# First group norm's per-channel statistics moved from VectorE bn_stats to ScalarE accumulating activations, with a new strip schedule, new semaphores and a rebalanced split of depthwise taps

A Trainium2 kernel in raw Bass, reviewed for correctness before it was run.

## The reference

~~~python
import numpy as np
import jax
import jax.numpy as jnp
def _softmax(x, axis=-1):
    return jax.nn.softmax(x, axis=axis)
def _gelu(x):
    return jax.nn.gelu(x, approximate=True)
def _silu(x):
    return jax.nn.silu(x)
def _sigmoid(x):
    return jax.nn.sigmoid(x)
def _layernorm(x, axis=-1, eps=1e-5):
    m = jnp.mean(x, axis=axis, keepdims=True)
    v = jnp.var(x, axis=axis, keepdims=True)
    return (x - m) / jnp.sqrt(v + eps)
def _scatter_add(tgt, idx, src, axis=0):
    return tgt.at[idx].add(src)
def _segment_sum(src, seg, n):
    return jax.ops.segment_sum(src, seg, n)
kernel_name = 'mk_conv_preact_d2_conv_nchw64_3ab5a7'
def setup_inputs(seed: int = 0):
    np.random.seed(seed)
    _w = jnp.asarray
    def _rec_inputs():
        import jax
        import jax.numpy as jnp
        _gk = jax.random.key(seed)
        x = -0.0002091 + 1 * jax.random.normal(jax.random.fold_in(_gk, 1), (32, 64, 112, 112), jnp.float32)
        return x
    x = _rec_inputs()
    def _L0_conv_setup():
        import jax, jax.numpy as jnp
        import numpy as np
        STRIDE = 1
        PADDING = 1
        key = jax.random.key(seed)
        k1, k2 = jax.random.split(key)
        inp = jax.random.normal(k1, (32, 64, 112, 112), dtype=jnp.float32)
        fan_out = 64 * 3 * 3
        weight = jax.random.normal(k2, (64, 64, 3, 3), dtype=jnp.float32) * jnp.sqrt(2.0 / fan_out)
        alpha = jnp.ones((64, 1, 1, 1), dtype=jnp.float32)
        return {'input': inp, 'weight': weight, 'alpha': alpha}
    _L0_conv_all = _L0_conv_setup()
    _L0_conv_in = {k: v for k, v in _L0_conv_all.items() if k in ('weight', 'alpha', )}
    del _L0_conv_all
    def _L1_conv_setup():
        import jax, jax.numpy as jnp
        from jax import lax
        import numpy as np
        B, DIM, HF, H, W, P = (4, 64, 128, 256, 256, 8)
        key = jax.random.key(seed)
        k0, k1, k2, k3, k4 = jax.random.split(key, 5)
        C2 = 2 * HF
        x = jax.random.normal(k0, (B, DIM, H, W), dtype=jnp.float32)
        w_in = jax.random.normal(k1, (C2, DIM), dtype=jnp.float32) * 0.05
        w_dw = jax.random.normal(k2, (C2, 1, 3, 3), dtype=jnp.float32) * 0.1
        fft_filt = 1.0 + 0.1 * jax.random.normal(k3, (C2, 1, 1, P, P // 2 + 1), dtype=jnp.float32)
        w_out = jax.random.normal(k4, (DIM, HF), dtype=jnp.float32) * 0.05
        return {'x': x, 'w_in': w_in, 'w_dw': w_dw, 'fft_filt': fft_filt, 'w_out': w_out}
    _L1_conv_all = _L1_conv_setup()
    _L1_conv_in = {k: v for k, v in _L1_conv_all.items() if k in ('w_in', 'w_dw', 'fft_filt', 'w_out', )}
    del _L1_conv_all
    return {
        "x": x,
        "L0_conv_weight": _L0_conv_in["weight"],
        "L0_conv_alpha": _L0_conv_in["alpha"],
        "L1_conv_w_in": _L1_conv_in["w_in"],
        "L1_conv_w_dw": _L1_conv_in["w_dw"],
        "L1_conv_fft_filt": _L1_conv_in["fft_filt"],
        "L1_conv_w_out": _L1_conv_in["w_out"],
    }
def reference(x, L0_conv_weight, L0_conv_alpha, L1_conv_w_in, L1_conv_w_dw, L1_conv_fft_filt, L1_conv_w_out):
    import jax
    import jax.numpy as jnp
    def _L0_conv_ref(input, weight, alpha):
        import jax, jax.numpy as jnp
        import numpy as np
        STRIDE = 1
        PADDING = 1
        sign = jnp.where(weight >= 0, 1.0, -1.0).astype(weight.dtype)
        binary_weight = sign * alpha
        bw = jax.lax.stop_gradient(binary_weight - weight) + weight
        out = jax.lax.conv_general_dilated(input, bw, window_strides=(STRIDE, STRIDE), padding=((PADDING, PADDING), (PADDING, PADDING)), dimension_numbers=('NCHW', 'OIHW', 'NCHW'))
        return out
    def _L1_conv_ref(x, w_in, w_dw, fft_filt, w_out):
        import jax, jax.numpy as jnp
        from jax import lax
        import numpy as np
        B, DIM, HF, H, W, P = (4, 64, 128, 256, 256, 8)
        h = jnp.einsum('oc,bchw->bohw', w_in, x)
        b, c, hh, ww = h.shape
        hp = h.reshape(b, c, hh // P, P, ww // P, P).transpose(0, 1, 2, 4, 3, 5)
        f = jnp.fft.rfft2(hp.astype(jnp.float32)) * fft_filt
        hp = jnp.fft.irfft2(f, s=(P, P))
        h = hp.transpose(0, 1, 2, 4, 3, 5).reshape(b, c, hh, ww)
        h = lax.conv_general_dilated(h, w_dw, (1, 1), 'SAME', feature_group_count=c, dimension_numbers=('NCHW', 'OIHW', 'NCHW'))
        x1, x2 = jnp.split(h, 2, axis=1)
        g = jax.nn.gelu(x1, approximate=False) * x2
        return jnp.einsum('oc,bchw->bohw', w_out, g)
    def _gn(v, G=32, eps=1e-5):
        B_, C_, H_, W_ = v.shape
        g = v.reshape(B_, G, C_ // G, H_, W_)
        m = jnp.mean(g, axis=(2, 3, 4), keepdims=True)
        s = jnp.var(g, axis=(2, 3, 4), keepdims=True)
        return ((g - m) / jnp.sqrt(s + eps)).reshape(v.shape)
    def _ln_c(v, eps=1e-6):
        m = jnp.mean(v, axis=1, keepdims=True)
        s = jnp.var(v, axis=1, keepdims=True)
        return (v - m) / jnp.sqrt(s + eps)
    def _ln_t(v, eps=1e-5):
        m = jnp.mean(v, axis=-1, keepdims=True)
        s = jnp.var(v, axis=-1, keepdims=True)
        return (v - m) / jnp.sqrt(s + eps)
    def _to_tokens(v):
        B_, C_, H_, W_ = v.shape
        return v.reshape(B_, C_, H_ * W_).transpose(0, 2, 1)
    def _from_tokens(t, like):
        B_, C_, H_, W_ = like.shape
        return t.transpose(0, 2, 1).reshape(B_, C_, H_, W_)
    x = x + _L0_conv_ref(_gn(x), L0_conv_weight, L0_conv_alpha)
    x = x + _L1_conv_ref(_gn(x), L1_conv_w_in, L1_conv_w_dw, L1_conv_fft_filt, L1_conv_w_out)
    return x
_drawn_inputs = setup_inputs
def setup_inputs(seed=0):
    import zlib
    import numpy as np
    out = dict(_drawn_inputs(seed))
    spreads = {'L0_conv_alpha': (1.0, 0.2)}
    factors = {'L1_conv_w_in': 8.0, 'L1_conv_w_dw': 8.0, 'L1_conv_fft_filt': 8.0, 'L1_conv_w_out': 8.0}
    for name, (base, spread) in spreads.items():
        noise = np.random.default_rng([zlib.crc32(name.encode()), seed]).standard_normal(out[name].shape)
        drawn = base * np.exp(spread * noise) if base else spread * noise
        out[name] = jnp.asarray(drawn.astype(out[name].dtype))
    for name, factor in factors.items():
        out[name] = (out[name] * factor).astype(out[name].dtype)
    return out
~~~

## The kernel before

This version passed the check below.

Parts that the change does not touch are left out, as marked.

~~~python
import numpy as np
import concourse.bass as bass
from concourse import mybir
from contextlib import ExitStack
F32 = mybir.dt.float32
F16 = mybir.dt.float16
ACT = mybir.ActivationFunctionType
ALU = mybir.AluOpType
AX = mybir.AxisListType
P = 8
C = 64
C2 = 256
HC = 128
ROWS = P
BW = 2 * P
BPX = P * BW
GN_EPS = 1e-5
RING_STRIPS = 4
ALL_TAPS = [(dy, dx) for dy in (-1, 0, 1) for dx in (-1, 0, 1)]
PE_TAPS = [[(0, 0), (0, -1), (0, 1), (-1, 0), (-1, -1)], [(0, 0), (0, -1), (0, 1)]]
def patch_basis():
    r, s = np.meshgrid(np.arange(P), np.arange(P), indexing="ij")
# ... lines 23 to 50 left out
def build(nc, x, conv_w, alpha, w_in, w_dw, filt, w_out, forward, inverse, pick, pair, apart, identity, out):
    B, _, H, W = x.shape
    STRIPS = H // ROWS
    NBLK = W // BW
    NPX = ROWS * W
    TILE = NPX // 2
    HALF_ROWS = ROWS // 2
    PITCH = W + 2
    RING = RING_STRIPS * ROWS
    NF = P * (P // 2 + 1)
    IMG = H * W
# ... lines 62 to 64 left out
    with ctx:
        def sb(name, shape, dt=F32):
            return ctx.enter_context(nc.sbuf_tensor(name, shape, dt))
        def sem(name):
            return ctx.enter_context(nc.semaphore(name))
# ... lines 70 to 80 left out
        wdw_16 = sb("wdw_16", [HC, 2, 9], F16)
        wdw_hi = sb("wdw_hi", [HC, 2, 9])
        wdw_lo = sb("wdw_lo", [HC, 2, 9])
        filt_sb = sb("filt_sb", [NF, C2])
        wout_sb = sb("wout_sb", [HC, C])
        craw = sb("craw", [128, 9, C])
        cge = sb("cge", [128, 9, C])
        csign = sb("csign", [128, 4, 3, 128], F16)
        mult = sb("mult", [BPX, C2])
        N_PE = max(len(k) for k in PE_TAPS)
        diag_hi = sb("diag_hi", [HC, 2, N_PE, HC], F16)
        diag_lo = sb("diag_lo", [HC, 2, N_PE, HC], F16)
        X = sb("X", [128, H, W])
        S = sb("S", [128, H + 2, PITCH], F16)
        n32 = sb("n32", [128, N32_BUFS, ROWS, W])
        bnx = sb("bnx", [128, 2 * STRIPS, 6])
        mvx = sb("mvx", [128, 2])
        groupx = sb("groupx", [128, 3])
        varx = sb("varx", [128, 1])
        vex = sb("vex", [128, 1])
        rstdx = sb("rstdx", [128, 1])
        nbx = sb("nbx", [128, 1])
        bn = sb("bn", [128, 2 * STRIPS, 6])
        mv = sb("mv", [128, 2])
        m_half = sb("m_half", [128, 1])
        group1 = sb("group1", [128, 3])
        var1 = sb("var1", [128, 1])
        ve1 = sb("ve1", [128, 1])
        rstd1 = sb("rstd1", [128, 1])
        nb1 = sb("nb1", [128, 1])
        xn = sb("xn", [128, NBLK, ROWS, BW])
# ... lines 112 to 116 left out
        h16 = sb("h16", [HC, 2, 2, RING, PITCH], F16)
        gel = sb("gel", [HC, NPX])
        g = sb("g", [HC, NPX])
        o = sb("o", [128, 2, NPX])
        PS = ctx.enter_context(nc.psum_tensor("PS", [128, 8, 512], F32))
        bank = [PS[:, i, :] for i in range(8)]
        def banks(a, n):
            return PS[:, a:a + 2, :].rearrange("p a b -> p (a b)")[:, 0:n]
        dma_const = sem("dma_const")
        dma_conv = sem("dma_conv")
        dma_x = [sem(f"dma_x{part}") for part in range(4)]
        dma_out = [sem("dma_out0"), sem("dma_out1")]
        pool_zero = sem("pool_zero")
# ... lines 130 to 135 left out
        pool_o = sem("pool_o")
        dve_prep = sem("dve_prep")
        dve_csign = sem("dve_csign")
        dve_sq = sem("dve_sq")
        pe_mult = sem("pe_mult")
        pe_statx = sem("pe_statx")
        pe_stat1 = sem("pe_stat1")
        pe_conv = sem("pe_conv")
        pe_xT = sem("pe_xT")
        pe_xf = sem("pe_xf")
        pe_hf = sem("pe_hf")
        pe_h = sem("pe_h")
        pe_dwA = sem("pe_dwA")
        pe_dwB = sem("pe_dwB")
        pe_out = sem("pe_out")
        act_statx = sem("act_statx")
        act_hi = sem("act_hi")
        act_xn = sem("act_xn")
        act_xT = sem("act_xT")
        act_xf = sem("act_xf")
        act_h = sem("act_h")
        act_h16 = sem("act_h16")
        act_gel = sem("act_gel")
        act_g = sem("act_g")
        act_o = sem("act_o")
        dve_bnx = sem("dve_bnx")
        dve_statx = sem("dve_statx")
        dve_conv = sem("dve_conv")
        dve_bn = sem("dve_bn")
        dve_stat1 = sem("dve_stat1")
        dve_tap = sem("dve_tap")
        dve_hf = sem("dve_hf")
        N_CONST = 12
        BACK, DW, OUT = 1, 3, 4
        def spread_over(counts):
            steps, j = {}, 0
            for t, n in counts:
                steps[t] = list(range(j, j + n))
                j += n
            assert j == STRIPS
            return steps
        STAT_STEPS = spread_over([(1, 3), (2, 3), (3, 3), (4, 2), (5, 3)])
        NORM_STEPS = spread_over([(7, 2), (8, 2), (9, 3), (10, 3), (11, 3), (12, 1)])
        CONV_STEPS = spread_over([(8, 1), (9, 2), (10, 3), (11, 3), (12, 3), (13, 2)])
        GROUP_STEP = 6
        LOADS = [(0, 0, 3), (0, 3, 11), (2, 11, 13), (3, 13, 14)]
        CONV_BANK = [0, 1, 7]
        HF_AFTER = 2
        def item(b, t, lag, prev, front):
            if t >= lag:
                return (b, t - lag, 0) if front else None
            return (b - 1, t - lag + STRIPS, 1) if prev else None
        def tap_pieces(s, dy):
            rows = [i for i in range(ROWS) if 0 <= s * ROWS + i + dy < H]
            if len(rows) == ROWS:
                return [(0, ROWS)]
            return [(rows[0], HALF_ROWS), (HALF_ROWS, rows[-1] + 1)]
        def pe_taps(s, half):
            return PE_TAPS[half] if half or (s + DW) % STRIPS in STAT_STEPS else PE_TAPS[half][:-1]
        def dve_taps(s, half):
            return [tap for tap in ALL_TAPS if tap not in pe_taps(s, half)]
        TAP_OPS = [[sum(len(tap_pieces(s, dy)) for dy, _ in dve_taps(s, half)) for half in range(2)]
                   for s in range(STRIPS)]
        TAPS_IMG = sum(map(sum, TAP_OPS))
        def tap_base(s, half):
            return sum(map(sum, TAP_OPS[:s])) + (TAP_OPS[s][0] if half else 0)
        def slot(parity, s):
            return (parity * STRIPS + s) % RING_STRIPS
        block = ctx.enter_context(nc.Block())
        @block.sync
        def _(sp):
            def load_x(b, parity, part):
                rows = slice(LOADS[part][1] * ROWS, LOADS[part][2] * ROWS)
                sp.dma_start(X[parity * C:(parity + 1) * C, rows, :].rearrange("p a b -> p (a b)"),
                             x[b, :, rows, :].rearrange("c a b -> c (a b)")).then_inc(dma_x[part], 16)
            for dst, src in ((c_fwd, forward), (c_inv, inverse), (c_pick, pick), (c_pair, pair), (c_apart, apart), (c_id, identity),
                             (filt_sb, filt), (wout_sb, w_out)):
                sp.dma_start(dst[:], src).then_inc(dma_const, 16)
            for part in range(len(LOADS)):
                load_x(0, 0, part)
            sp.dma_start(wdw_sb[:], w_dw.rearrange("(a c) t -> c a t", a=2)).then_inc(dma_const, 16)
            sp.dma_start(win_sb[0:C], w_in).then_inc(dma_const, 16)
            sp.dma_start(win_sb[C:128], w_in).then_inc(dma_const, 16)
            sp.dma_start(alpha_sb[0:C], alpha).then_inc(dma_const, 16)
            sp.dma_start(craw[0:C], conv_w).then_inc(dma_conv, 16)
            sp.dma_start(craw[C:128], conv_w).then_inc(dma_conv, 16)
            sp.dma_start(alpha_sb[C:128], alpha).then_inc(dma_conv, 16)
            def image(b, parity, prev, front, more):
                for t in range(STRIPS if front else OUT):
                    if strip := item(b, t, OUT, prev, front):
                        bb, w, back = strip
                        side = slice((parity + back) % 2 * C, ((parity + back) % 2 + 1) * C)
                        sp.wait_ge(pool_o, bb * STRIPS + w + 1)
                        sp.dma_start(out[bb, :, w * ROWS:(w + 1) * ROWS, :].rearrange("c a b -> c (a b)"),
                                     o[side, w % 2, :]).then_inc(dma_out[w % 2], 16)
                    if more and t == 0:
                        sp.wait_ge(dve_bnx, b * 2 * STRIPS + 2 * STRIPS)
                    for part, (step, _, _) in enumerate(LOADS):
                        if more and t == step:
                            load_x(b + 1, 1 - parity, part)
            image(0, 0, False, True, True)
            with sp.Fori(0, (B - 2) // 2) as pair_of:
                image(sp.snap(pair_of * 2 + 1), 1, True, True, True)
                image(sp.snap(pair_of * 2 + 2), 0, True, True, True)
            image(B - 1, 1, True, True, False)
            image(B, 0, True, False, False)
            sp.wait_ge(dma_out[0], B * 16 * (STRIPS // 2))
            sp.wait_ge(dma_out[1], B * 16 * (STRIPS // 2))
        @block.gpsimd
        def _(pool):
            nc.gpsimd.memset(S[:], 0.0).then_inc(pool_zero, 1)
            nc.gpsimd.memset(csign[:], 0.0).then_inc(pool_zero, 1)
            nc.gpsimd.memset(mvx[:], 0.0).then_inc(pool_zero, 1)
            nc.gpsimd.memset(mv[:], 0.0).then_inc(pool_zero, 1)
            nc.gpsimd.memset(xn[:], 0.0).then_inc(pool_zero, 1)
# ... lines 251 to 254 left out
            def rstd_x(b):
                pool.wait_ge(dve_statx, b * 4 + 3)
                nc.gpsimd.tensor_tensor(rstdx[:], vex[:], m_half[:], ALU.pow).then_inc(pool_rstdx, 1)
            def rstd_1(b):
                pool.wait_ge(dve_stat1, b * 5 + 4)
                nc.gpsimd.tensor_tensor(rstd1[:], ve1[:], m_half[:], ALU.pow).then_inc(pool_rstd1, 1)
            def low_part(b, parity, j):
                side = slice(parity * C, (parity + 1) * C)
                pool.wait_ge(act_hi, b * STRIPS + j + 1)
                rows = S[side, 1 + j * ROWS:1 + (j + 1) * ROWS, 1:1 + W]
                nc.gpsimd.tensor_tensor(rows, n32[side, j % N32_BUFS], rows, ALU.subtract).then_inc(pool_lo, 1)
            def image(b, parity, prev, front, more):
                for t in range(STRIPS if front else OUT):
                    strip = item(b, t, BACK, prev, front)
                    out_strip = item(b, t, OUT, prev, front)
                    dw = item(b, t, DW, prev, front)
                    if front and t == 0:
                        if prev:
                            pool.wait_ge(pool_g, b * STRIPS - DW)
                        pool.wait_ge(pool_lo, b * STRIPS + STRIPS)
                        rstd_1(b)
                        pool.wait_ge(pool_rstd1, b + 1)
                    if front:
                        if t == 0:
                            pass
                        elif t > DW or prev:
                            pool.wait_ge(pool_g, b * STRIPS + t - DW)
                        elif t > BACK:
                            pool.wait_ge(pool_h, 2 * (b * STRIPS + t - 1))
# ... lines 284 to 287 left out
                        pool.wait_ge(act_xf, b * STRIPS + t + 1)
                        nc.gpsimd.tensor_tensor(xf[C:128], xf32[C:128], xf[C:128], ALU.subtract).then_inc(pool_xf, 1)
                        pool.wait_ge(pool_xf, b * STRIPS + t + 1)
                    if strip:
                        bb, i, h_back = strip
                        row = slot((parity + h_back) % 2, i) * ROWS
                        for half in range(2):
                            pool.wait_ge(act_h16, 2 * (bb * STRIPS + i) + half + 1)
                            nc.gpsimd.tensor_tensor(h16[:, 1, half, row:row + ROWS, 1:1 + W],
                                                    h[:, half, 1 + row:1 + row + ROWS, 1:1 + W],
                                                    h16[:, 0, half, row:row + ROWS, 1:1 + W],
                                                    ALU.subtract).then_inc(pool_h, 1)
                    if out_strip:
                        wb, w, back = out_strip
# ... lines 302 to 306 left out
                        pool.wait_ge(act_o, wb * STRIPS + w + 1)
                        nc.gpsimd.tensor_tensor(o[side, w % 2, :], o[side, w % 2, :],
                                                X[side, w * ROWS:(w + 1) * ROWS, :].rearrange("p r c -> p (r c)"),
                                                ALU.add).then_inc(pool_o, 1)
                    if dw:
# ... lines 312 to 314 left out
                        pool.wait_ge(act_g, bb * STRIPS + s + 1)
                        nc.gpsimd.tensor_tensor(g[:], g[:], gel[:], ALU.mult).then_inc(pool_g, 1)
                    if more and t == GROUP_STEP:
                        rstd_x(b + 1)
                    if more and t in NORM_STEPS:
                        pool.wait_ge(pool_g, bb * STRIPS + s + 1)
                        for j in NORM_STEPS[t]:
                            low_part(b + 1, 1 - parity, j)
            rstd_x(0)
            pool.wait_ge(pool_rstdx, 1)
            for j in range(STRIPS):
                low_part(0, 0, j)
            image(0, 0, False, True, True)
            with pool.Fori(0, (B - 2) // 2) as pair_of:
                image(pool.snap(pair_of * 2 + 1), 1, True, True, True)
                image(pool.snap(pair_of * 2 + 2), 0, True, True, True)
            image(B - 1, 1, True, True, False)
            image(B, 0, True, False, False)
        @block.scalar
        def _(act):
            def groups_to_sbuf(b):
                act.wait_ge(pe_statx, b + 1)
                nc.scalar.copy(groupx[:], bank[6][:, 0:3]).then_inc(act_statx, 1)
            def normalise_strip(b, parity, j):
                side, other = (slice(q * C, (q + 1) * C) for q in (parity, 1 - parity))
                if j == 0:
                    act.wait_ge(dve_statx, b * 4 + 4)
                if j >= N32_BUFS:
                    act.wait_ge(pool_lo, b * STRIPS + j - N32_BUFS + 1)
                src = X[side, j * ROWS:(j + 1) * ROWS, :]
                for dst in (n32[side, j % N32_BUFS], S[other, 1 + j * ROWS:1 + (j + 1) * ROWS, 1:1 + W],
                            S[side, 1 + j * ROWS:1 + (j + 1) * ROWS, 1:1 + W]):
                    last = nc.scalar.activation(dst, src, ACT.Identity, bias=nbx[side], scale=rstdx[side])
                last.then_inc(act_hi, 1)
            def image(b, parity, prev, front, more):
                side = slice(parity * C, (parity + 1) * C)
                def normalise_x1(m):
                    if m == 0:
                        act.wait_ge(dve_stat1, b * 5 + 5)
                    if prev or m:
                        act.wait_ge(pe_xT, b * STRIPS + m)
                    nc.scalar.activation(xn[0:C].rearrange("p k r c -> p r k c"),
                                         X[side, m * ROWS:(m + 1) * ROWS, :].rearrange("p r (k c) -> p r k c", c=BW),
                                         ACT.Identity, bias=nb1[side], scale=rstd1[side]).then_inc(act_xn, 1)
                for t in range(STRIPS if front else OUT):
                    back_strip = item(b, t, BACK, prev, front)
                    out_strip = item(b, t, OUT, prev, front)
                    if front and t == 0:
                        normalise_x1(0)
                    if back_strip:
# ... lines 365 to 367 left out
                        for half in range(2):
                            if half == 0:
                                if i >= 3:
                                    act.wait_ge(dve_tap, bb * TAPS_IMG + tap_base(i - 2, 0))
                                elif back or prev:
                                    act.wait_ge(dve_tap, (bb - 1) * TAPS_IMG + tap_base(i + STRIPS - 2, 0))
                            act.wait_ge(pe_h, 2 * (bb * STRIPS + i) + half + 1)
                            src = banks(4 + 2 * half, NBLK * BPX).rearrange("p (k r c) -> p k r c", k=NBLK, r=ROWS)
                            if at == 0:
# ... lines 377 to 381 left out
                            nc.scalar.activation(
                                h[:, half, 1 + row:1 + row + ROWS, 1:1 + W].rearrange("p r (k c) -> p k r c", c=BW),
                                src, ACT.Copy).then_inc(act_h, 1)
                    dw = item(b, t, DW, prev, front)
                    def gated():
                        bb, s, _ = dw
                        act.wait_ge(dve_tap, bb * TAPS_IMG + tap_base(s, 1))
                        if s or prev:
                            act.wait_ge(pool_g, bb * STRIPS + s)
                        nc.scalar.activation(gel[:].rearrange("p (a b) -> p a b", a=2), PS[:, 0:2, 0:TILE],
                                             ACT.Gelu).then_inc(act_gel, 1)
                    if front:
                        n = t
                        act.wait_ge(pe_xT, b * STRIPS + n + 1)
                        if n or prev:
                            act.wait_ge(pe_xf, b * STRIPS + n)
                        nc.scalar.activation(xT[:], bank[4][:, 0:NBLK * C].rearrange("p (k c) -> p k c", c=C).unsqueeze(2)
                                             .broadcast_to([BPX, NBLK, 2, C]), ACT.Copy).then_inc(act_xT, 1)
                        if more and t == GROUP_STEP:
                            groups_to_sbuf(b + 1)
                    if dw:
                        gated()
                    if front:
                        act.wait_ge(pe_xf, b * STRIPS + n + 1)
                        if n or prev:
                            act.wait_ge(pe_hf, 2 * (b * STRIPS + n))
                        spectrum = banks(6, NBLK * BPX).rearrange("p (k f) -> p k f", k=NBLK)
                        nc.scalar.activation(xf32[C:128], spectrum[C:128], ACT.Copy)
                        nc.scalar.activation(xf[:], spectrum, ACT.Copy).then_inc(act_xf, 1)
                    if out_strip:
                        wb, w, out_back = out_strip
                        side_out = slice((parity + out_back) % 2 * C, ((parity + out_back) % 2 + 1) * C)
                        act.wait_ge(pe_out, wb * STRIPS + w + 1)
                        if w >= 2 or prev:
                            act.wait_ge(dma_out[w % 2], 16 * (wb * (STRIPS // 2) + w // 2))
                        for q in range(2):
                            last = nc.scalar.activation(o[side_out, w % 2, q * TILE:(q + 1) * TILE],
                                                        bank[5][q * C:(q + 1) * C, 0:TILE], ACT.Copy)
                        last.then_inc(act_o, 1)
                    if dw:
                        bb, s, _ = dw
                        act.wait_ge(dve_tap, bb * TAPS_IMG + tap_base(s, 1) + TAP_OPS[s][1])
                        if s or prev:
                            act.wait_ge(pe_out, bb * STRIPS + s)
                        nc.scalar.activation(g[:].rearrange("p (a b) -> p a b", a=2), PS[:, 2:4, 0:TILE],
                                             ACT.Copy).then_inc(act_g, 1)
                    if back_strip:
                        bb, i, back = back_strip
                        for half in range(2):
                            act.wait_ge(act_h, 2 * (bb * STRIPS + i) + half + 1)
                            nc.scalar.activation(h16[:, 0, half, row:row + ROWS, 1:1 + W],
                                                 h[:, half, 1 + row:1 + row + ROWS, 1:1 + W],
                                                 ACT.Copy).then_inc(act_h16, 1)
                    if front and n + 1 < STRIPS:
                        normalise_x1(n + 1)
                    if more:
                        for j in NORM_STEPS.get(t, ()):
                            normalise_strip(b + 1, 1 - parity, j)
            groups_to_sbuf(0)
            act.wait_ge(pool_zero, 8)
            for j in range(STRIPS):
                normalise_strip(0, 0, j)
            image(0, 0, False, True, True)
            with act.Fori(0, (B - 2) // 2) as pair_of:
                image(act.snap(pair_of * 2 + 1), 1, True, True, True)
                image(act.snap(pair_of * 2 + 2), 0, True, True, True)
            image(B - 1, 1, True, True, False)
            image(B, 0, True, False, False)
        @block.vector
        def _(dve):
            dve.wait_ge(dma_conv, 48)
            nc.vector.tensor_scalar(cge[:], craw[:], 0.0, 2.0, ALU.is_ge, ALU.mult).then_inc(dve_sq, 1)
            dve.wait_ge(dve_sq, 1)
            dve.wait_ge(pool_zero, 8)
            for d in range(4):
                for odd in range(2):
                    ky = d - odd
                    if 0 <= ky < 3:
                        nc.vector.tensor_scalar(csign[:, d, :, odd * C:(odd + 1) * C], cge[:, 3 * ky:3 * ky + 3, :],
                                                1.0, None, ALU.subtract).then_inc(dve_csign, 1)
            dve.wait_ge(dma_const, 16 * N_CONST)
            nc.vector.tensor_copy(win_hi[:], win_sb[:]).then_inc(dve_sq, 1)
            nc.vector.tensor_copy(wdw_16[:], wdw_sb[:]).then_inc(dve_sq, 1)
            dve.wait_ge(dve_sq, 3)
            nc.vector.tensor_tensor(win_lo[:], win_sb[:], win_hi[:], ALU.subtract).then_inc(dve_prep, 1)
            nc.vector.tensor_copy(wdw_hi[:], wdw_16[:]).then_inc(dve_sq, 1)
            nc.vector.tensor_tensor(wdw_lo[:], wdw_sb[:], wdw_16[:], ALU.subtract).then_inc(dve_sq, 1)
            dve.wait_ge(dve_sq, 5)
            for half in range(2):
                for k, (dy, dx) in enumerate(PE_TAPS[half]):
                    at = (dy + 1) * 3 + dx + 1
                    nc.vector.tensor_scalar(diag_hi[:, half, k, :], c_id[:], wdw_hi[:, half, at:at + 1], None, ALU.mult)
                    nc.vector.tensor_scalar(diag_lo[:, half, k, :], c_id[:], wdw_lo[:, half, at:at + 1], None,
                                            ALU.mult).then_inc(dve_prep, 1)
            dve.wait_ge(pe_mult, 1)
            nc.vector.tensor_copy(mult[:], bank[5][:, 0:C2]).then_inc(dve_prep, 1)
            def strip_statx(b, parity, strips):
                side = slice(parity * C, (parity + 1) * C)
                for j in strips:
                    for part, (_, first, _) in enumerate(LOADS):
                        if j == first:
                            dve.wait_ge(dma_x[part], b * 16 + 16)
                    for k in range(2):
                        row0 = j * ROWS + k * HALF_ROWS
                        nc.vector.bn_stats(bnx[side, 2 * j + k, :],
                                           X[side, row0:row0 + HALF_ROWS, :].rearrange("p a b -> p (a b)")).then_inc(dve_bnx, 1)
            def channel_statx(b, parity):
                side, other = (slice(q * C, (q + 1) * C) for q in (parity, 1 - parity))
                dve.wait_ge(dve_bnx, 2 * (b * STRIPS + STRIPS))
                nc.vector.memset(mvx[other], 0.0)
                nc.vector.bn_aggr(mvx[side], bnx[side].rearrange("p a b -> p (a b)")).then_inc(dve_statx, 1)
            def group_statx(b):
                dve.wait_ge(act_statx, b + 1)
                nc.vector.scalar_tensor_tensor(out=varx[:], in0=groupx[:, 2:3], scalar=groupx[:, 2:3],
                                               in1=groupx[:, 1:2], op0=ALU.mult, op1=ALU.add).then_inc(dve_statx, 1)
                dve.wait_ge(dve_statx, b * 4 + 2)
                nc.vector.tensor_scalar(vex[:], varx[:], GN_EPS, None, ALU.add).then_inc(dve_statx, 1)
            def shift_x(b):
                dve.wait_ge(pool_rstdx, b + 1)
                nc.vector.scalar_tensor_tensor(out=nbx[:], in0=groupx[:, 0:1], scalar=-1.0, in1=rstdx[:],
                                               op0=ALU.mult, op1=ALU.mult).then_inc(dve_statx, 1)
            def taps(bb, parity, s, half, which):
                base = bb * TAPS_IMG + tap_base(s, half)
                k = 0
                for n, (dy, dx) in enumerate(dve_taps(s, half)):
                    at = (dy + 1) * 3 + dx + 1
                    for i0, i1 in tap_pieces(s, dy):
                        k += 1
                        if n not in which:
                            continue
                        if k > 1:
                            dve.wait_ge(dve_tap, base + k - 1)
                        elif half == 0:
                            dve.wait_ge(pe_dwA, bb * STRIPS + s + 1)
                        else:
                            dve.wait_ge(pe_dwB, bb * STRIPS + s + 1)
                        if dy == 1 and s + 1 < STRIPS and dve_taps(s, half)[n - 1][0] != 1:
                            dve.wait_ge(act_h, 2 * (bb * STRIPS + s + 1) + half + 1)
                        row = 1 + slot(parity, s) * ROWS + i0 + dy
                        src = h[:, half, row:row + i1 - i0, 1 + dx:1 + dx + W]
# ... lines 522 to 528 left out
                        nc.vector.scalar_tensor_tensor(out=acc, in0=src, scalar=wdw_sb[:, half, at:at + 1], in1=acc,
                                                       op0=ALU.mult, op1=ALU.add).then_inc(dve_tap, 1)
            def convolved(b, parity, strips):
                side = slice(parity * C, (parity + 1) * C)
                def evacuate(pos, j):
                    dve.wait_ge(pe_conv, b * STRIPS + j + 1)
                    for odd in range(2):
                        rows = slice(j * ROWS + odd, (j + 1) * ROWS, 2)
                        nc.vector.scalar_tensor_tensor(
                            out=X[side, rows, :],
                            in0=bank[CONV_BANK[pos % 3]][odd * C:(odd + 1) * C, 0:TILE].rearrange("p (r c) -> p r c", c=W),
                            scalar=alpha_sb[odd * C:(odd + 1) * C], in1=X[side, rows, :],
                            op0=ALU.mult, op1=ALU.add).then_inc(dve_conv, 1)
                def statistics(j):
                    dve.wait_ge(dve_conv, 2 * (b * STRIPS + j) + 2)
                    for k in range(2):
                        row0 = j * ROWS + k * HALF_ROWS
                        nc.vector.bn_stats(bn[side, 2 * j + k, :],
                                           X[side, row0:row0 + HALF_ROWS, :].rearrange("p a b -> p (a b)")).then_inc(dve_bn, 1)
                for first in range(0, len(strips), 3):
                    for pos in range(first, min(first + 2, len(strips))):
# ... lines 550 to 554 left out
                if strips[-1] == STRIPS - 1:
                    other = slice((1 - parity) * C, (2 - parity) * C)
                    dve.wait_ge(dve_bn, 2 * (b * STRIPS + STRIPS))
                    nc.vector.memset(mv[other], 0.0)
                    nc.vector.bn_aggr(mv[side], bn[side].rearrange("p a b -> p (a b)")).then_inc(dve_stat1, 1)
            def group_stat1(b):
                dve.wait_ge(pe_stat1, b + 1)
                nc.vector.tensor_copy(group1[:], bank[2][:, 0:3]).then_inc(dve_stat1, 1)
                dve.wait_ge(dve_stat1, b * 5 + 2)
                nc.vector.scalar_tensor_tensor(out=var1[:], in0=group1[:, 2:3], scalar=group1[:, 2:3],
                                               in1=group1[:, 1:2], op0=ALU.mult, op1=ALU.add).then_inc(dve_stat1, 1)
                dve.wait_ge(dve_stat1, b * 5 + 3)
                nc.vector.tensor_scalar(ve1[:], var1[:], GN_EPS, None, ALU.add).then_inc(dve_stat1, 1)
            def image(b, parity, prev, front, more):
                side = slice(parity * C, (parity + 1) * C)
                for t in range(STRIPS if front else OUT):
                    dw = item(b, t, DW, prev, front)
                    back_strip = item(b, t, BACK, prev, front)
                    if dw:
                        bb, s, back = dw
                        par = (parity + back) % 2
                        taps(bb, par, s, 0, range(0, 1))
                    if more and t == GROUP_STEP:
                        channel_statx(b + 1, 1 - parity)
                    if t == 0 and front:
                        group_stat1(b)
                    if dw:
                        taps(bb, par, s, 0, range(1, HF_AFTER))
                    if t == 0 and front:
                        dve.wait_ge(pool_rstd1, b + 1)
                        nc.vector.scalar_tensor_tensor(out=nb1[:], in0=group1[:, 0:1], scalar=-1.0, in1=rstd1[:],
                                                       op0=ALU.mult, op1=ALU.mult).then_inc(dve_stat1, 1)
                    if back_strip:
                        fb, i, _ = back_strip
                        if i or back_strip[2] or prev:
                            dve.wait_ge(pe_h, 2 * (fb * STRIPS + i))
                        for part, (at, k0, k1) in enumerate(((6, 0, 4), (4, 4, NBLK))):
                            dve.wait_ge(pe_hf, 2 * (fb * STRIPS + i) + part + 1)
                            nc.vector.tensor_tensor(
                                hf[:, k0:k1, :], banks(at, (k1 - k0) * C2).rearrange("p (k c) -> p k c", c=C2),
                                mult[:].unsqueeze(1).broadcast_to([BPX, k1 - k0, C2]), ALU.mult).then_inc(dve_hf, 1)
                    if dw:
                        taps(bb, par, s, 0, range(HF_AFTER, 9))
                        taps(bb, par, s, 1, range(9))
                    if more and t == GROUP_STEP + 1:
                        shift_x(b + 1)
                    if more and t in STAT_STEPS:
                        strip_statx(b + 1, 1 - parity, STAT_STEPS[t])
                    if more and t == GROUP_STEP:
                        group_statx(b + 1)
                    if more and t in CONV_STEPS:
                        convolved(b + 1, 1 - parity, CONV_STEPS[t])
            strip_statx(0, 0, range(STRIPS))
            channel_statx(0, 0)
            group_statx(0)
            shift_x(0)
            convolved(0, 0, range(STRIPS))
            image(0, 0, False, True, True)
            with dve.Fori(0, (B - 2) // 2) as pair_of:
                image(dve.snap(pair_of * 2 + 1), 1, True, True, True)
                image(dve.snap(pair_of * 2 + 2), 0, True, True, True)
            image(B - 1, 1, True, True, False)
            image(B, 0, True, False, False)
        @block.tensor
        def _(pe):
            def groups(into, channels):
                nc.tensor.matmul(into[:, 0:2], c_pair[:], channels[:], start=True, stop=True)
                return nc.tensor.matmul(into[:, 2:3], c_apart[:], channels[:, 0:1], start=True, stop=True)
            def groups_x(b):
                pe.wait_ge(dve_statx, b * 4 + 1)
                groups(bank[6], mvx).then_inc(pe_statx, 1)
            def convolution(b, strips, banks01=None, bank7=None):
                for pos, j in enumerate(strips):
                    pe.wait_ge(pool_lo, b * STRIPS + min(j + 2, STRIPS))
                    if pos >= 3:
                        pe.wait_ge(dve_conv, 2 * (b * STRIPS + j - 2))
                    if pos == 0 and banks01:
                        pe.wait_ge(*banks01)
                    if pos == 2 and bank7:
                        pe.wait_ge(*bank7)
                    for d in range(4):
# ... lines 636 to 664 left out
            convolution(0, range(STRIPS))
            pe.wait_ge(dve_prep, sum(map(len, PE_TAPS)) + 2)
            def image(b, parity, prev, front, more):
                for t in range(STRIPS if front else OUT):
                    back_strip = item(b, t, BACK, prev, front)
# ... lines 670 to 764 left out
def kernel(x, L0_conv_weight, L0_conv_alpha, L1_conv_w_in, L1_conv_w_dw, L1_conv_fft_filt, L1_conv_w_out):
# ... lines 766 to 780 left out
    aps = {name: nc.dram_tensor(f"in_{name}", a.shape, F32, kind="ExternalInput").ap() for name, a in arrays.items()}
    out = nc.dram_tensor("out_x", arrays["x"].shape, F32, kind="ExternalOutput").ap()
# ... lines 783 to 786 left out
~~~

## The change

The change takes most of the first normalisation's statistics off the busy VectorE. ScalarE now makes two accumulating passes over each strip of the next image: a plain sum, and a sum of squares about a per-channel shift taken from the first strip. VectorE only computes that shift with `bn_stats`/`bn_aggr` and turns the 28 partial sums into mean and variance. With VectorE relieved, `MORE_ON_PE` is empty, so the fifth tap of half 0 always runs on VectorE.

~~~diff
--- before.py
+++ after.py
@@ -92,9 +92,14 @@
         diag_lo = sb("diag_lo", [HC, 2, N_PE, HC], F16)
         X = sb("X", [128, H, W])
         S = sb("S", [128, H + 2, PITCH], F16)
         n32 = sb("n32", [128, N32_BUFS, ROWS, W])
-        bnx = sb("bnx", [128, 2 * STRIPS, 6])
+        bnx = sb("bnx", [128, 2, 6])
+        firstx = sb("firstx", [128, 2])
+        sums = sb("sums", [128, 2, STRIPS])
+        totals = sb("totals", [128, 2])
+        offset = sb("offset", [128, 2])
+        junk = sb("junk", [128, NPX])
         mvx = sb("mvx", [128, 2])
         groupx = sb("groupx", [128, 3])
         varx = sb("varx", [128, 1])
         vex = sb("vex", [128, 1])
@@ -147,8 +152,9 @@
         pe_h = sem("pe_h")
         pe_dwA = sem("pe_dwA")
         pe_dwB = sem("pe_dwB")
         pe_out = sem("pe_out")
+        act_sum = sem("act_sum")
         act_statx = sem("act_statx")
         act_hi = sem("act_hi")
         act_xn = sem("act_xn")
         act_xT = sem("act_xT")
@@ -158,8 +164,9 @@
         act_gel = sem("act_gel")
         act_g = sem("act_g")
         act_o = sem("act_o")
         dve_bnx = sem("dve_bnx")
+        dve_sums = sem("dve_sums")
         dve_statx = sem("dve_statx")
         dve_conv = sem("dve_conv")
         dve_bn = sem("dve_bn")
         dve_stat1 = sem("dve_stat1")
@@ -173,14 +180,17 @@
                 steps[t] = list(range(j, j + n))
                 j += n
             assert j == STRIPS
             return steps
-        STAT_STEPS = spread_over([(1, 3), (2, 3), (3, 3), (4, 2), (5, 3)])
+        STAT_STEPS = {1: [(0, j) for j in range(5)], 2: [(1, j) for j in range(5)],
+                      3: [(0, j) for j in range(5, 11)], 4: [(1, j) for j in range(5, 11)],
+                      5: [(what, j) for what in range(2) for j in range(11, STRIPS)]}
         NORM_STEPS = spread_over([(7, 2), (8, 2), (9, 3), (10, 3), (11, 3), (12, 1)])
         CONV_STEPS = spread_over([(8, 1), (9, 2), (10, 3), (11, 3), (12, 3), (13, 2)])
         GROUP_STEP = 6
         LOADS = [(0, 0, 3), (0, 3, 11), (2, 11, 13), (3, 13, 14)]
         CONV_BANK = [0, 1, 7]
+        MORE_ON_PE = ()
         HF_AFTER = 2
         def item(b, t, lag, prev, front):
             if t >= lag:
                 return (b, t - lag, 0) if front else None
@@ -190,9 +200,9 @@
             if len(rows) == ROWS:
                 return [(0, ROWS)]
             return [(rows[0], HALF_ROWS), (HALF_ROWS, rows[-1] + 1)]
         def pe_taps(s, half):
-            return PE_TAPS[half] if half or (s + DW) % STRIPS in STAT_STEPS else PE_TAPS[half][:-1]
+            return PE_TAPS[half] if half or (s + DW) % STRIPS in MORE_ON_PE else PE_TAPS[half][:-1]
         def dve_taps(s, half):
             return [tap for tap in ALL_TAPS if tap not in pe_taps(s, half)]
         TAP_OPS = [[sum(len(tap_pieces(s, dy)) for dy, _ in dve_taps(s, half)) for half in range(2)]
                    for s in range(STRIPS)]
@@ -228,9 +238,9 @@
                         sp.wait_ge(pool_o, bb * STRIPS + w + 1)
                         sp.dma_start(out[bb, :, w * ROWS:(w + 1) * ROWS, :].rearrange("c a b -> c (a b)"),
                                      o[side, w % 2, :]).then_inc(dma_out[w % 2], 16)
                     if more and t == 0:
-                        sp.wait_ge(dve_bnx, b * 2 * STRIPS + 2 * STRIPS)
+                        sp.wait_ge(act_sum, b * 2 * STRIPS + 2 * STRIPS)
                     for part, (step, _, _) in enumerate(LOADS):
                         if more and t == step:
                             load_x(b + 1, 1 - parity, part)
             image(0, 0, False, True, True)
@@ -331,8 +341,24 @@
             image(B - 1, 1, True, True, False)
             image(B, 0, True, False, False)
         @block.scalar
         def _(act):
+            def sum_strips(b, parity, todo, done):
+                side = slice(parity * C, (parity + 1) * C)
+                for k, (what, j) in enumerate(todo):
+                    n = b * 2 * STRIPS + done + k
+                    for part, (_, first, _) in enumerate(LOADS):
+                        if j == first and what == 0:
+                            act.wait_ge(dma_x[part], b * 16 + 16)
+                    if (what, j) == (1, 0):
+                        act.wait_ge(dve_bnx, b * 3 + 3)
+                    if not isinstance(n, int) or n >= 2:
+                        act.wait_ge(act_sum, n - 1)
+                    nc.scalar.activation(junk[j % 2 * C:(j % 2 + 1) * C],
+                                         X[side, j * ROWS:(j + 1) * ROWS, :].rearrange("p a b -> p (a b)"),
+                                         ACT.Square if what else ACT.Copy, scale=-1.0 if what else 1.0,
+                                         bias=firstx[side, 0:1] if what else 0.0,
+                                         accum_out=sums[side, what, j:j + 1]).then_inc(act_sum, 1)
             def groups_to_sbuf(b):
                 act.wait_ge(pe_statx, b + 1)
                 nc.scalar.copy(groupx[:], bank[6][:, 0:3]).then_inc(act_statx, 1)
             def normalise_strip(b, parity, j):
@@ -433,11 +459,14 @@
                                                  h[:, half, 1 + row:1 + row + ROWS, 1:1 + W],
                                                  ACT.Copy).then_inc(act_h16, 1)
                     if front and n + 1 < STRIPS:
                         normalise_x1(n + 1)
+                    if more and t in STAT_STEPS:
+                        sum_strips(b + 1, 1 - parity, STAT_STEPS[t], sum(len(STAT_STEPS.get(u, ())) for u in range(t)))
                     if more:
                         for j in NORM_STEPS.get(t, ()):
                             normalise_strip(b + 1, 1 - parity, j)
+            sum_strips(0, 0, [(what, j) for what in range(2) for j in range(STRIPS)], 0)
             groups_to_sbuf(0)
             act.wait_ge(pool_zero, 8)
             for j in range(STRIPS):
                 normalise_strip(0, 0, j)
@@ -474,23 +503,31 @@
                     nc.vector.tensor_scalar(diag_lo[:, half, k, :], c_id[:], wdw_lo[:, half, at:at + 1], None,
                                             ALU.mult).then_inc(dve_prep, 1)
             dve.wait_ge(pe_mult, 1)
             nc.vector.tensor_copy(mult[:], bank[5][:, 0:C2]).then_inc(dve_prep, 1)
-            def strip_statx(b, parity, strips):
+            def first_strip_statx(b, parity):
                 side = slice(parity * C, (parity + 1) * C)
-                for j in strips:
-                    for part, (_, first, _) in enumerate(LOADS):
-                        if j == first:
-                            dve.wait_ge(dma_x[part], b * 16 + 16)
-                    for k in range(2):
-                        row0 = j * ROWS + k * HALF_ROWS
-                        nc.vector.bn_stats(bnx[side, 2 * j + k, :],
-                                           X[side, row0:row0 + HALF_ROWS, :].rearrange("p a b -> p (a b)")).then_inc(dve_bnx, 1)
+                dve.wait_ge(dma_x[0], b * 16 + 16)
+                for k in range(2):
+                    nc.vector.bn_stats(bnx[side, k, :], X[side, k * HALF_ROWS:(k + 1) * HALF_ROWS, :]
+                                       .rearrange("p a b -> p (a b)")).then_inc(dve_bnx, 1)
+                dve.wait_ge(dve_bnx, b * 3 + 2)
+                nc.vector.memset(offset[side], 0.0)
+                nc.vector.bn_aggr(firstx[side], bnx[side].rearrange("p a b -> p (a b)")).then_inc(dve_bnx, 1)
             def channel_statx(b, parity):
-                side, other = (slice(q * C, (q + 1) * C) for q in (parity, 1 - parity))
-                dve.wait_ge(dve_bnx, 2 * (b * STRIPS + STRIPS))
-                nc.vector.memset(mvx[other], 0.0)
-                nc.vector.bn_aggr(mvx[side], bnx[side].rearrange("p a b -> p (a b)")).then_inc(dve_statx, 1)
+                side = slice(parity * C, (parity + 1) * C)
+                dve.wait_ge(act_sum, b * 2 * STRIPS + 2 * STRIPS)
+                nc.vector.reduce_sum(totals[side], sums[side], axis=AX.X).then_inc(dve_sums, 1)
+                dve.wait_ge(dve_sums, b * 3 + 1)
+                nc.vector.tensor_scalar(mvx[side, 0:1], totals[side, 0:1], 1.0 / IMG, None, ALU.mult)
+                nc.vector.scalar_tensor_tensor(out=offset[side, 0:1], in0=totals[side, 0:1], scalar=1.0 / IMG,
+                                               in1=firstx[side, 0:1], op0=ALU.mult, op1=ALU.subtract).then_inc(dve_sums, 1)
+                dve.wait_ge(dve_sums, b * 3 + 2)
+                nc.vector.tensor_tensor(offset[side, 1:2], offset[side, 0:1], offset[side, 0:1],
+                                        ALU.mult).then_inc(dve_sums, 1)
+                dve.wait_ge(dve_sums, b * 3 + 3)
+                nc.vector.scalar_tensor_tensor(out=mvx[side, 1:2], in0=totals[side, 1:2], scalar=1.0 / IMG,
+                                               in1=offset[side, 1:2], op0=ALU.mult, op1=ALU.subtract).then_inc(dve_statx, 1)
             def group_statx(b):
                 dve.wait_ge(act_statx, b + 1)
                 nc.vector.scalar_tensor_tensor(out=varx[:], in0=groupx[:, 2:3], scalar=groupx[:, 2:3],
                                                in1=groupx[:, 1:2], op0=ALU.mult, op1=ALU.add).then_inc(dve_statx, 1)
@@ -597,15 +634,15 @@
                         taps(bb, par, s, 0, range(HF_AFTER, 9))
                         taps(bb, par, s, 1, range(9))
                     if more and t == GROUP_STEP + 1:
                         shift_x(b + 1)
-                    if more and t in STAT_STEPS:
-                        strip_statx(b + 1, 1 - parity, STAT_STEPS[t])
+                    if more and t == min(STAT_STEPS):
+                        first_strip_statx(b + 1, 1 - parity)
                     if more and t == GROUP_STEP:
                         group_statx(b + 1)
                     if more and t in CONV_STEPS:
                         convolved(b + 1, 1 - parity, CONV_STEPS[t])
-            strip_statx(0, 0, range(STRIPS))
+            first_strip_statx(0, 0)
             channel_statx(0, 0)
             group_statx(0)
             shift_x(0)
             convolved(0, 0, range(STRIPS))
~~~

## The check

The check is the build for the chip, then a run in the instruction-level simulator with its race detector on. The run must end, and the outputs must be finite and agree with the reference within bounds. The ways it can end:

A. it passes
B. a data race: two accesses to the same memory (SBUF, PSUM or DRAM) that nothing orders, a PSUM bank conflict among them
C. a semaphore race: a wait that different increments can meet, or an increment or clear that is not ordered with a wait and can change what the wait sees
D. deadlock or hang: instructions wait on each other for ever, whether the build finds the cycle, the simulator stops, or the run times out
E. NaN or inf turns up in an output or on the way
F. wrong values: finite, but they differ from the reference by more than the check allows
G. a read of memory that was never written or still holds another tile's data, or an access out of bounds
H. the build refuses the kernel: no space, an operand or instruction that the hardware rules do not allow, or a check of the builder such as low-precision accumulation
I. the chip stops the program with an error

## The review, before the run

Figures: STRIPS = 14, NPX = 896, IMG = 12544, and 28 accumulating activations per image.

**X and `dma_x`.** SP now gates the next load with `sp.wait_ge(act_sum, b * 2 * STRIPS + 2 * STRIPS)`. ScalarE waits on all four `dma_x` parts at j = 0, 3, 11 and 13. VectorE's wait on part 0 is covered because activation (1, 0) waits for `dve_bnx, b * 3 + 3`. No later increment can meet an old wait. Later VectorE writes to X are ordered through `act_hi`, `pool_lo` and `pe_conv`. Safe.

**Counts.** `dve_bnx` rises by 3 per image (two `bn_stats`, one `bn_aggr`), matching the waits +2 and +3. `dve_sums` rises by 3, with waits +1, +2 and +3. `dve_statx` stays at 4 per image. `done` is 0, 5, 10, 16, 22 for t = 1 to 5, and the total is 28. Safe.

**Deadlock.** ScalarE at t = 2 needs VectorE's shift from t = 1, which needs only ScalarE work issued earlier. `channel_statx` at t = 6 needs sums issued at t = 5. The prologue sums need loads and VectorE preparation. No cycle found.

**Taps.** `pe_taps`, `dve_taps`, `TAP_OPS` and `tap_base` share one rule. Strips 12, 13, 0, 1 and 2 now use the four-tap form that the other strips already used. Split rows at s = 0 go through `tap_pieces`, as half 1 already does. Safe.

**Numerics.** Variance is E[(x−f)²] − (mean−f)², with f near the mean, so there is no cancellation. `Square` with scale −1 and bias f gives (f−x)². The `firstx` and `sums` slices are reused two images later, behind `act_sum` and `dve_statx`. Fine.

**`mvx[other]`.** The per-image `memset(mvx[other], 0.0)` is gone. The other half now holds the previous image's statistics when `groups` multiplies all 128 rows by `c_pair` and `c_apart`. If those matrices are block diagonal, this is harmless, since only `[side]` is consumed. If they mix halves, every image from 1 onward is wrong. The matrices are not visible, so this stays open.

**`junk`, the least trusted place.** Every activation writes a discarded full result to `junk[j % 2 * C:(j % 2 + 1) * C]`. Reuse is protected only by `act.wait_ge(act_sum, n - 1)`, which proves that activations 0 to n−2 have finished. That is enough only if consecutive activations alternate halves, but the half follows j and not n.

- Prologue: (0,13) then (1,0) uses halves 1 then 0. Safe.
- t = 1 to t = 2: n = 4 is (0,4) and n = 5 is (1,0), both half 0. Intervening self-waits such as `act_h` cover n = 4 if ScalarE completes in order.
- t = 2/3, 3/4 and 4/5: j = 4→5, 10→5 and 10→11 change half. Safe.
- Inside t = 5: j runs 11, 12, 13, 11, 12, 13, so halves run 1, 0, 1, 1, 0, 1. n = 24 is (0,13) and n = 25 is (1,11), and both write `junk[64:128]`.

The wait before n = 25 is `act_sum >= 24` within the image. That proves only n = 0 to 23. No `dma_x` or `dve_bnx` wait falls there, because what = 1 and j = 11. The two activations are adjacent, write the same 896 columns and have nothing ordering them. The pattern first appears in image 0 at t = 5.

The data is discarded, so values are unaffected. The outcome depends on whether the detector counts unfinished writes of one engine as ordered. The alternating halves and the self-wait suggest it does not; no adjacent unsynchronised overwrite by ScalarE or VectorE is visible in the passing version to show otherwise.

**Build.** SBUF grows by about 3 KiB per partition, mostly `junk`. A rough total of the visible tensors leaves room below 208 KiB. The output and `accum_out` may start at different partitions. An output starting at a different partition from its input already occurs in `normalise_strip`; the accumulator case is new.

Chances: A 0.30, B 0.47, C 0.02, D 0.02, E 0.02, F 0.12, G 0.01, H 0.03, I 0.01.

Forecast: B.

## The result

The version failed with a data race.

~~~text
RaceCondition: Single-core race (core 0)
WRITE(junk) without proper synchronization with prior op WRITE(junk) which is Activation instruction #157, but this WRITE is only synchronized with Activation instructions through #156.
Prior Instruction I-4846 : ACT Activation wait:S[act_sum]>=51 out=[dt.float32@junk_set+57344:[[896, 64], [1, 896]], dt.float32@sums_set+1805:[[28, 64], [1, 1]]] in=[dt.float32@X_set+814464:[[12544, 64], [1, 896]], 0, 1, 0] func=ActivationFunctionType.Copy  update:S[act_sum]++1
Current Instruction I-4848 : ACT Activation wait:S[act_sum]>=52 out=[dt.float32@junk_set+57344:[[896, 64], [1, 896]], dt.float32@sums_set+1817:[[28, 64], [1, 1]]] in=[dt.float32@X_set+812672:[[12544, 64], [1, 896]], dt.float32@firstx_set+128:[[2, 64], [1, 1]], -1, 0] func=ActivationFunctionType.Square  update:S[act_sum]++1
~~~

## The repair

A later version passed the same check. Against the failing version:

~~~diff
--- before.py
+++ after.py
@@ -347,19 +347,19 @@
                 for k, (what, j) in enumerate(todo):
                     n = b * 2 * STRIPS + done + k
                     for part, (_, first, _) in enumerate(LOADS):
                         if j == first and what == 0:
                             act.wait_ge(dma_x[part], b * 16 + 16)
                     if (what, j) == (1, 0):
                         act.wait_ge(dve_bnx, b * 3 + 3)
                     if not isinstance(n, int) or n >= 2:
                         act.wait_ge(act_sum, n - 1)
-                    nc.scalar.activation(junk[j % 2 * C:(j % 2 + 1) * C],
+                    nc.scalar.activation(junk[(done + k) % 2 * C:((done + k) % 2 + 1) * C],
                                          X[side, j * ROWS:(j + 1) * ROWS, :].rearrange("p a b -> p (a b)"),
                                          ACT.Square if what else ACT.Copy, scale=-1.0 if what else 1.0,
                                          bias=firstx[side, 0:1] if what else 0.0,
                                          accum_out=sums[side, what, j:j + 1]).then_inc(act_sum, 1)
             def groups_to_sbuf(b):
                 act.wait_ge(pe_statx, b + 1)
                 nc.scalar.copy(groupx[:], bank[6][:, 0:3]).then_inc(act_statx, 1)
             def normalise_strip(b, parity, j):
                 side, other = (slice(q * C, (q + 1) * C) for q in (parity, 1 - parity))
~~~

## Why

**The fault.** Two lines of `sum_strips` rest on different counters. Reuse of the scratch tile is guarded by

`act.wait_ge(act_sum, n - 1)`

with `n = b * 2 * STRIPS + done + k`, the running number of the accumulating activation. When that wait passes, activations 0 to n−2 have finished, but n−1 may still be in flight. This is enough for a two-half scratch only if activations n−1 and n use different halves.

The half is chosen by the strip:

`nc.scalar.activation(junk[j % 2 * C:(j % 2 + 1) * C],`

So the guard holds only where the parity of `j` changes between consecutive activations.

**Where it breaks.** The last statistics step is

`5: [(what, j) for what in range(2) for j in range(11, STRIPS)]`

It issues j = 11, 12, 13, 11, 12, 13. The halves are 1, 0, 1, 1, 0, 1. The third and fourth activations share half 1.

**The message, counted out.** STRIPS is 14, so there are 28 activations per image, and `done` is 22 at t = 5.

- The prior write goes to `junk_set+57344`, which is 64 · 896: partition 64, half 1.
- Its sum goes to `sums_set+1805`. 1805 = 64 · 28 + 13, so it is the side at partition 64, what 0, j = 13.
- Its input `X_set+814464` is 64 · 12544 + 13 · 896, which agrees.
- This is image 1's sums, issued from image 0's t = 5, so n = 28 + 22 + 2 = 52 and the wait is `act_sum` >= 51, as printed.
- The current write has `sums_set+1817` = 64 · 28 + 14 + 11, so what 1 and j = 11. It has n = 53 and wait 52.
- A count of 52 covers activations 0 to 51. Number 52, the prior writer of the same 64 × 896 block, is left out.

The tool's "#157" against "only synchronized ... through #156" shows the same shortfall of one.

No other wait falls between the two. The `dma_x` wait requires `what == 0`, and the `dve_bnx` wait requires `(1, 0)`.

**Other same-half neighbours.** (0, 4) and (1, 0) are also consecutive and both use half 0, but they lie in t = 1 and t = 2. Between them ScalarE issues `h` activations and waits on `act_h` for them. The tool did not report that pair, which agrees with its being ordered that way.

**The repair.** The single changed line selects the half by `(done + k) % 2`. Since `b * 2 * STRIPS` is even, this is the parity of n, and it stays a Python number even when `b` is a register. Consecutive activations now always alternate halves, across steps and images too. The last user of a half is n−2, which is exactly what `act_sum >= n - 1` proves.

This is a real cure: it makes the existing wait cover the reuse, and adds neither a wait nor a buffer.

**What has nothing to do with it.** The repair leaves everything else in the change as it was, and that version passed. So the removed `memset(mvx[other], 0.0)`, the new variance arithmetic, the empty `MORE_ON_PE`, and an output and `accum_out` on different partitions are not faults under this check.

**Not settled.** The run stopped at the first race. That later images repeat it follows from the arithmetic only (not run).

## On a chip

Probably only the checker objects: `junk` appears only in lines of the diff, where it is written and never read, and the useful results go to separate columns of `sums`. This rests on the code; no run on a chip is shown.

## The review in hindsight

The review was right, and it named the exact pair. The deciding step was to test the wait's assumption rather than its count: "That is enough only if consecutive activations alternate halves, but the half follows j and not n." It then compared the halves in the prologue, across the step boundaries and inside t = 5, and found that "n = 24 is (0,13) and n = 25 is (1,11), and both write `junk[64:128]`". The tool's offsets decode to those two activations in image 1.

It also placed the first occurrence correctly, in image 0 at t = 5, and explained why the earlier pair at n = 4 and 5 is covered by other waits. Its remaining doubt was whether the detector treats two unfinished writes of one engine as ordered. The `- 1` in the wait and the two halves were the code's own sign that it does not, and the review read them that way.

The question it left open on `mvx[other]`, which may account for part of the 0.12 on F, is settled under this check by the repaired version passing without that memset. No real flaw.

## What to carry to other kernels

When a wait allows one operation to stay in flight over a two-slot scratch, check whether the slot index and the wait follow the same counter. Where the slot follows a data index such as a strip number, list the slots in issue order and look for equal neighbours, above all where one step runs two passes over an odd number of strips. A scratch tile that nobody reads is still checked for overlapping writes, even between instructions of one engine such as ScalarE.
